# A change to a kernel

A Trainium2 kernel in Tile for eight cores. Each change is traced through the code before it is run; then its result is given, and at the end why.

## The inputs

From the reference program:

~~~python
kernel_name = 'mk_sandwich_d1_jaxref_r4_d6cbc8'
~~~

The reference program's inputs, by name, type and shape, before any split over the cores:

~~~text
L0_attn_x: bfloat16 [4, 1024, 256]
L0_attn_W_in: bfloat16 [512, 256]
L0_attn_conv_w: bfloat16 [256, 3]
L0_attn_W_x: bfloat16 [96, 256]
L0_attn_W_dt: bfloat16 [256, 64]
L0_attn_b_dt: bfloat16 [256]
L0_attn_A_log: bfloat16 [256, 16]
L0_attn_D_param: bfloat16 [256]
L0_attn_W_C: bfloat16 [256, 16]
L0_attn_W_out: bfloat16 [256, 256]
L0_ffn_gate_w: bfloat16 [8, 256]
L0_ffn_W1: bfloat16 [8, 256, 1024]
L0_ffn_b1: bfloat16 [8, 1024]
L0_ffn_W2: bfloat16 [8, 1024, 256]
L0_ffn_b2: bfloat16 [8, 256]
L0_ffn_sW1: bfloat16 [256, 1024]
L0_ffn_sb1: bfloat16 [1024]
L0_ffn_sW2: bfloat16 [1024, 256]
L0_ffn_sb2: bfloat16 [256]
~~~

## The kernel

This version passes the check below.

~~~python
from concourse import mybir
import concourse.bass as bass
from concourse.replica_groups import get_hbm_peer, logical_to_physical_core_id
from concourse.kernels.custom_comms.operand import get_peer_info
from concourse.libnrt import PhysicalAddress
F32 = mybir.dt.float32
BF = mybir.dt.bfloat16
ALU = mybir.AluOpType
AF = mybir.ActivationFunctionType
POOL = mybir.EngineType.Pool
ENG = mybir.EngineType
T, D, N, R, H, F, E = 1024, 256, 16, 64, 256, 1024, 8
L = 512
NCH = T // L
HL = L // 2
TB = HL // 128
KS = 3
C = 96
EPS = 1e-5
DTEPS = 1e-5
def input_shard_spec():
    return {
        "L0_attn_x": (("core_a", "core_b"), None, None),
        "L0_attn_W_dt": ("hbm", None),
        "L0_attn_b_dt": ("hbm",),
        "L0_attn_A_log": ("hbm", None),
        "L0_attn_D_param": ("hbm",),
        "L0_attn_W_C": ("hbm", None),
    }
def rank_pa(arm, r):
    base = arm.logical - arm.logical % 8
    phys = logical_to_physical_core_id(base + r, arm.node_id_4)
    return PhysicalAddress.from_phys(phys % 128, node_id=arm.node_id_4)
def kernel(tc, ins, outs):
    nc = tc.nc
    from contextlib import ExitStack
    with ExitStack() as ctx:
        _body(ctx, tc, nc, ins, outs)
def _body(ctx, tc, nc, ins, outs):
    I = lambda n: ins["L0_attn_" + n]
    G = lambda n: ins["L0_ffn_" + n]
    V, S, P_, PE = nc.vector, nc.scalar, nc.gpsimd, nc.tensor
    cst = ctx.enter_context(tc.sbuf_pool(name="cst", bufs=1))
    drm = ctx.enter_context(tc.tile_pool(name="drm", bufs=1, space=bass.MemoryType.DRAM))
    wk = ctx.enter_context(tc.sbuf_pool(name="wk", bufs=2))
    ps = ctx.enter_context(tc.psum_pool(name="ps", bufs=1))
    def psum(tag, shape, dt=F32):
        return ps.tile(shape, dt, name=tag, tag=tag, bufs={"w": 4, "bx": 2, "ss": 1, "acc": 1}[tag])
    spid = nc.sync.partition_id()
    sh = spid % 2
    x = I("x")[0]
    xt = wk.tile([128, 8, D], BF, name="xt", tag="p4", bufs=4)
    xv = x.rearrange("(j p) d -> p j d", p=128)
    nc.sync.dma_start(out=xt[:, 0:3], in_=xv[:, 0:3])
    nc.scalar.dma_start(out=xt[:, 3:5], in_=xv[:, 3:5])
    win = cst.tile([128, 4, D], BF, name="win")
    Win = I("W_in")
    cw = cst.tile([128, 2, 3], BF, name="cw")
    wxd = cst.tile([64, D], BF, name="wxd")
    wxb = cst.tile([16, D], BF, name="wxb")
    wxc = cst.tile([16, D], BF, name="wxc")
    wdt = cst.tile([128, R], BF, name="wdt")
    wc = cst.tile([128, N], BF, name="wc")
    vec = cst.tile([128, 2], BF, name="vec")
    alog = cst.tile([128, N], BF, name="alog")
    gw = cst.tile([8, H], BF, name="gw")
    nc.sync.dma_start(out=cw[:], in_=I("conv_w").rearrange("(k p) j -> p k j", p=128))
    nc.scalar.dma_start(out=win[:], in_=Win.rearrange("(k p) d -> p k d", p=128))
    wout = cst.tile([128, 2, D], BF, name="wout")
    nc.scalar.dma_start(out=wout[:], in_=I("W_out").rearrange("(k p) d -> p k d", p=128))
    nc.scalar.dma_start(out=alog[:], in_=I("A_log")[:, :])
    nc.sync.dma_start(out=wdt[:], in_=I("W_dt")[:, :])
    nc.sync.dma_start(out=wc[:], in_=I("W_C")[:, :])
    nc.sync.dma_start(out=wxd[:], in_=I("W_x")[0:64, :])
    nc.scalar.dma_start(out=wxb[:], in_=I("W_x")[64:80, :])
    nc.sync.dma_start(out=wxc[:], in_=I("W_x")[80:96, :])
    nc.sync.dma_start(out=xt[:, 5:8], in_=xv[:, 5:8])
    nc.sync.dma_start(out=gw[:], in_=G("gate_w")[:, :])
    with nc.allow_non_contiguous_dma(reason="per-partition vectors"):
        nc.sync.dma_start(out=vec[:, 0:1], in_=I("b_dt")[:].rearrange("(p o) -> p o", o=1))
        nc.sync.dma_start(out=vec[:, 1:2], in_=I("D_param")[:].rearrange("(p o) -> p o", o=1))
    xres = cst.tile([128, NCH, TB, D], BF, name="xres")
    for c in range(NCH):
        nc.sync.dma_start(
            out=xres[:, c],
            in_=x[bass.ds(sh * HL + c * L, HL), :].rearrange("(j p) d -> p j d", p=128))
    yr = cst.tile([128, NCH, HL], BF, name="yr")
    b1 = cst.tile([8, E, 128], BF, name="b1")
    nc.sync.dma_start(out=b1[:], in_=G("b1").rearrange("e (k f) -> k e f", k=8))
    sb1 = cst.tile([8, 128], BF, name="sb1")
    nc.sync.dma_start(out=sb1[:], in_=G("sb1").rearrange("(k f) -> k f", k=8))
    b2 = cst.tile([8, H], BF, name="b2")
    nc.sync.dma_start(out=b2[0:8], in_=G("b2")[:, :])
    sb2 = cst.tile([1, H], BF, name="sb2")
    nc.sync.dma_start(out=sb2[:], in_=G("sb2").rearrange("(o f) -> o f", o=1))
    sw1 = cst.tile([128, 2, F], BF, name="sw1")
    nc.sync.dma_start(out=sw1[:], in_=G("sW1").rearrange("(k p) f -> p k f", p=128))
    sw2 = cst.tile([128, 8, H], BF, name="sw2")
    nc.sync.dma_start(out=sw2[:], in_=G("sW2").rearrange("(k p) f -> p k f", p=128))
    wpd = drm.tile([NCH, 2 * E, HL], BF, name="wpd")
    big = drm.tile([NCH, 128, 8, TB, D], BF, name="big")
    w1 = cst.tile([128, E, 2, F], BF, name="w1")
    w2 = cst.tile([128, E, 8, H], BF, name="w2")
    def load_experts(es, after=None):
        for e in es:
            for dst, src in ((w1[:, e], G("W1")[e].rearrange("(k p) f -> p k f", p=128)),
                             (w2[:, e], G("W2")[e].rearrange("(k p) f -> p k f", p=128))):
                d = nc.sync.dma_start(out=dst, in_=src)
                if after is not None:
                    tc.add_manual_dep(d.ins, after.ins.name,
                                      mybir.DependencyInfo(mybir.DependencyClass.Sync, mybir.DependencyReason.DATA),
                                      reason="keeps the queues free for the exchange")
    load_experts(range(4))
    ident = cst.tile([128, 128], BF, name="ident")
    xnT = wk.tile([128, 2, T + 2], BF, name="xnT", tag="xnT", bufs=1)
    mhalf = cst.tile([128, 8], F32, name="mhalf")
    cmx = cst.tile([1, NCH], mybir.dt.int32, name="cmx")
    one1 = cst.tile([128, 1], F32, name="one1")
    zr = cst.tile([1, 128], BF, name="zr")
    tri = cst.tile([128, 128], BF, name="tri")
    ones = cst.tile([128, 128], BF, name="ones")
    io = cst.tile([128, C], F32, name="io")
    iop = cst.tile([128, 1], F32, name="iop")
    iob = cst.tile([128, C], BF, name="iob")
    sl = cst.tile([128, N], BF, name="sl")
    mv = cst.tile([128, 8, 2], F32, name="mv")
    rs = cst.tile([128, 8], F32, name="rs")
    cwf = cst.tile([128, 2, 3], F32, name="cwf")
    dg = cst.tile([128, 2, 3, 128], BF, name="dg")
    wcv = wk.tile([128, 2, 2, 3, 128], BF, name="wcv", tag="Pm", bufs=1)
    wdtT = cst.tile([64, 128], BF, name="wdtT")
    wcT = cst.tile([16, 128], BF, name="wcT")
    wbg = cst.tile([128, 48], BF, name="wbg")
    wbT = wbg[:, 0:32].rearrange("p (k n) -> p k n", k=2)
    gT = wbg[:, 32:48].rearrange("p (k n) -> p k n", k=2)
    wdc = cst.tile([128, 2, 2, 128], BF, name="wdc")
    vecf = cst.tile([128, 2], F32, name="vecf")
    xs = cst.tile([128, 2, T], BF, name="xs")
    sp = cst.tile([128, T], F32, name="sp")
    sz = cst.tile([128, NCH, TB, D], BF, name="sz")
    wzT = cst.tile([128, 2, D], BF, name="wzT")
    woT = cst.tile([128, 2, D], BF, name="woT")
    gsn = cst.tile([128, 8], F32, name="gsn")
    bT = cst.tile([128, 72], F32, name="bT")
    sb1T = bT[:, 64:72]
    def ln_stats(in_ap, mv_ap):
        st = wk.tile([128, 6], F32, name="st", tag="st", bufs=8)
        V.bn_stats(out=st[:], in_=in_ap)
        V.bn_aggr(out=mv_ap, in_=st[:])
    def rstd(out_ap, var_ap, eps=EPS):
        w = out_ap.shape[1]
        ve = wk.tile([128, 8], F32, name="ve", tag="ve", bufs=4)
        P_.tensor_scalar(out=ve[:, 0:w], in0=var_ap, scalar1=eps, scalar2=None, op0=ALU.add)
        P_.tensor_tensor(out=out_ap, in0=ve[:, 0:w], in1=mhalf[:, 0:w], op=ALU.pow)
    def attn_xn(lo_, hi_):
        for j in range(lo_, hi_):
            V.tensor_scalar(out=xt[:, j], in0=xt[:, j], scalar1=mv[:, j, 0:1], scalar2=rs[:, j:j + 1],
                            op0=ALU.subtract, op1=ALU.mult)
    def attn_tr(lo_, hi_, copy=None):
        j = lo_
        while j < hi_:
            w = min(2, hi_ - j)
            pt = psum("w", [128, 2, 256])
            for hb in range(2):
                for i in range(w):
                    PE.matmul(pt[:, hb, i * 128:(i + 1) * 128], xt[:, j + i, hb * 128:(hb + 1) * 128], ident[:],
                              start=True, stop=True)
            (copy or S.copy)(xnT[:, :, 1 + j * 128:1 + (j + w) * 128], pt[:, :, 0:w * 128])
            j += w
    na = cst.tile([128, N], F32, name="na")
    nab = cst.tile([128, N], F32, name="nab")
    def xs_mm(pt, t0, w, k, lo_=0, hi_=6):
        for i in range(lo_, hi_):
            hb, j = i // 3, i % 3
            PE.matmul(pt, wcv[:, hb, k, j], xnT[:, hb, t0 + j:t0 + j + w], start=i == 0, stop=i == 5)
    def tanh_(pt, w=512):
        e_ = wk.tile([128, 512], F32, name="sil", tag="f2k", bufs=4)
        S.activation(e_[:, 0:w], pt, AF.Tanh)
        return e_[:, 0:w]
    def silu_mult(out, pt, e_):
        V.scalar_tensor_tensor(out=out, in0=e_, scalar=1.0, in1=pt, op0=ALU.add, op1=ALU.mult)
    def dt_mm(t0, w):
        pt = psum("w", [128, 512])
        for k in range(2):
            PE.matmul(pt[:, 0:w], wdc[:, k, 0], xs[:, k, t0:t0 + w], start=k == 0, stop=k == 1)
        return pt
    def sp_in(pt, w):
        m = wk.tile([128, 512], F32, name="spm", tag="f2k", bufs=4)
        V.tensor_scalar(out=m[:, 0:w], in0=pt[:, 0:w], scalar1=vecf[:, 0:1], scalar2=40.0, op0=ALU.add, op1=ALU.min)
        return m
    def sp_exp(m, w):
        S.activation(m[:, 0:w], m[:, 0:w], AF.Exp)
    def sp_ln(m, w):
        S.activation(m[:, 0:w], m[:, 0:w], AF.Ln, bias=one1[:])
    def sp_out(pt, m, t0, w):
        V.scalar_tensor_tensor(out=sp[:, t0:t0 + w], in0=pt[:, 0:w], scalar=vecf[:, 0:1], in1=m[:, 0:w], op0=ALU.add, op1=ALU.max)
    def tr_weight(src, dst, sc):
        pt = psum("w", [128, 512])
        for hb in range(2):
            for k in range(2):
                PE.matmul(pt[:, hb * 256 + k * 128:hb * 256 + (k + 1) * 128], src(k, hb), ident[:], start=True, stop=True)
        S.activation(dst[:], pt[:].rearrange("p (h e) -> p h e", h=2), AF.Copy, scale=sc)
    def z_mm(c):
        pt = psum("acc" if c else "w", [128, 512])
        for tb in range(TB):
            for hb in range(2):
                PE.matmul(pt[:, tb * 256:(tb + 1) * 256],
                          xnT[:, hb, bass.ds(ph * HL + (1 + c * L + tb * 128), 128)],
                          wzT[:, hb], start=hb == 0, stop=hb == 1)
        return pt
    out_v = outs[0].rearrange("b (c h j p) d -> p b h c j d", c=NCH, h=2, p=128)
    out_w = outs[0].rearrange("b (c q p) d -> p b c q d", c=NCH, p=128)
    Ans = {}
    Us = {}
    G_ = [(0, n, 0, L // 2) for n in range(KS)] + [(0, n, L // 2, L) for n in range(KS)]
    G_ += [(0, n, 0, L) for n in range(KS, N)]
    S1 = len(G_)
    G_ += [(1, n, 0, L) for n in range(N)]
    def exps(lo_, hi_):
        for s in range(lo_, hi_):
            c, n, a, b = G_[s]
            if a == 0:
                Ans[c, n] = wk.tile([128, L], F32, name="An", tag="An", bufs=16)
            S.activation(Ans[c, n][:, a:b], sp[:, c * L + a:c * L + b], AF.Exp, bias=nab[:, n:n + 1], scale=na[:, n:n + 1])
    def prep_b(c, a=0, b=L):
        pt = psum("w", [128, 512])
        for q in range(a // 128, b // 128):
            for k in range(2):
                PE.matmul(pt[:, q * 16:(q + 1) * 16], xs[:, k, c * L + q * 128:c * L + (q + 1) * 128], wbT[:, k],
                          start=k == 0, stop=k == 1)
        return pt
    def prep_b2(c, pt, a=0, b=L):
        if a == 0:
            Us[c, "bt"] = wk.tile([128, L // 128, N], BF, name="bt", tag="bt", bufs=2)
        Us[c, "btq"] = b
        q0, q1 = a // 128, b // 128
        V.tensor_copy(Us[c, "bt"][:, q0:q1], pt[:, q0 * 16:q1 * 16].rearrange("p (q n) -> p q n", n=N))
    def prep_u(c, a=0, b=L, ev=None):
        if a == 0:
            Us[c, "u"] = wk.tile([128, L], BF, name="u", tag="u", bufs=1)
            Us[c, "uT"] = wk.tile([128, L // 128, 128], BF, name="uT", tag="uT", bufs=2)
        u, uT = Us[c, "u"], Us[c, "uT"]
        V.scalar_tensor_tensor(out=u[:, a:b], in0=sp[:, c * L + a:c * L + b], scalar=DTEPS,
                               in1=xs[:, bass.ds(vh, 1), c * L + a:c * L + b].rearrange("p o t -> p (o t)"),
                               op0=ALU.add, op1=ALU.mult)
        pt = psum("w", [128, 512])
        for q in range(a // 128, b // 128):
            PE.matmul(pt[:, q * 128:(q + 1) * 128], u[:, q * 128:(q + 1) * 128], ident[:], start=True, stop=True)
        (ev or S.copy)(uT[:, a // 128:b // 128], pt[:, a:b].rearrange("p (q d) -> p q d", d=128))
    def prep_c(c):
        pt = psum("w", [128, 512])
        for k in range(2):
            PE.matmul(pt[:], wdc[:, k, 1], xs[:, k, c * L:(c + 1) * L], start=k == 0, stop=k == 1)
        cb = wk.tile([128, L], BF, name="cb", tag="cb", bufs=2)
        S.copy(cb[:], pt[:])
        Us[c, "cb"] = cb
    def diag(s):
        if ("dg", s) in Us or s >= len(G_):
            return
        c, n, a, b = G_[s]
        q0, q1 = a // 128, b // 128
        dgb = Us["dg", s] = wk.tile([128, L // 128, 128], BF, name="dgb", tag="dgb", bufs=4)
        P_.affine_select(out=dgb[:, q0:q1], in_=Us[c, "bt"][:, q0:q1, n:n + 1].to_broadcast([128, q1 - q0, 128]),
                         compare_op=ALU.is_equal, fill=0.0, base=0,
                         pattern=[[0, q1 - q0], [-1, 128]], channel_multiplier=1)
    def heat(pt, k):
        for _ in range(k):
            PE.matmul(pt[:], ident[:], xnT[:, 0, 0:512], start=True, stop=True)
    def bx_mm(s, hot=None):
        diag(s)
        c, n, a, b = G_[s]
        bx = Us["bx", s] = psum("bx", [128, L])
        heat(bx, 1 if hot is None else hot)
        for q in range(a // 128, b // 128):
            PE.matmul(bx[:, q * 128:(q + 1) * 128], Us[c, "uT"][:, q], Us["dg", s][:, q], start=True, stop=True)
    def ss_zero(ss):
        PE.matmul(ss[:], zr[:], ones[0:1, 0:1].to_broadcast([1, L]), start=True, stop=False)
    def scan_pe(s, ss, hot=None):
        c, n, a, b = G_[s]
        def acc():
            PE.matmul(ss[:, a:b], ident[:], Us.pop(("sn", s))[:, a:b], start=c == 1 and n == 0, stop=n == N - 1)
        if n == N - 1:
            acc()
        if s + 2 < len(G_):
            bx_mm(s + 2, hot)
        if n < N - 1:
            acc()
    def scan_dve(s):
        c, n, a, b = G_[s]
        sn = Us["sn", s] = wk.tile([128, L], BF, name="sn", tag="sn", bufs=3)
        Us["last"] = V.tensor_tensor_scan(out=sn[:, a:b], data0=Ans[c, n][:, a:b], data1=Us["bx", s][:, a:b],
                             initial=0.0 if c == 0 and a == 0 else sl[:, n:n + 1], op0=ALU.mult, op1=ALU.add)
        if c + 1 < NCH and b < L:
            P_.tensor_copy(sl[:, n:n + 1], sn[:, b - 1:b])
        if s + 3 < len(G_) and Us.get((G_[s + 3][0], "btq"), 0) >= G_[s + 3][3]:
            diag(s + 3)
        if c + 1 < NCH and b == L:
            P_.tensor_copy(sl[:, n:n + 1], sn[:, b - 1:b])
    def scan_y(c, ss):
        cb = Us[c, "cb"]
        y = wk.tile([128, 2, HL], BF, name="y", tag="y", bufs=2)
        for i, hh in ((0, 1 - vh), (1, vh)):
            t1 = wk.tile([128, HL], F32, name="t1", tag="f2k", bufs=4)
            V.tensor_tensor(out=t1[:], in0=ss[:, bass.ds(hh * HL, HL)], in1=cb[:, bass.ds(hh * HL, HL)], op=ALU.mult)
            V.scalar_tensor_tensor(out=y[:, i], in0=xs[:, bass.ds(vh, 1), bass.ds(hh * HL + c * L, HL)].rearrange("p o t -> p (o t)"),
                                   scalar=vecf[:, 1:2], in1=t1[:], op0=ALU.mult, op1=ALU.add)
            yield y
    def route(c, y, st):
        x1 = wk.tile([128, TB, H], F32, name="x1", tag="x1", bufs=2)
        hi = wk.tile([128, TB, H], BF, name="hi", tag="hi", bufs=2)
        xh = wk.tile([128, TB, H], BF, name="xh", tag="xh", bufs=1)
        lo = wk.tile([128, TB, H], BF, name="lo", tag="lo", bufs=1)
        gt = wk.tile([128, TB, H], F32, name="gt", tag="f2k", bufs=4)
        mv1 = wk.tile([128, 2, TB, 2], F32, name="mv1", tag="mv1", bufs=2)
        rs1 = wk.tile([128, 2, TB], F32, name="rs1", tag="rs1", bufs=2)
        pt = psum("w", [128, 512])
        if c == 0:
            heat(pt, 4)
        for tb in range(TB):
            PE.matmul(pt[:, tb * 256:(tb + 1) * 256], y[:, 1, tb * 128:(tb + 1) * 128], woT[:, bass.ds(ph, 1)].rearrange("p o d -> p (o d)"), start=True, stop=False)
            PE.matmul(pt[:, tb * 256:(tb + 1) * 256], yr[:, c, tb * 128:(tb + 1) * 128], woT[:, bass.ds(1 - ph, 1)].rearrange("p o d -> p (o d)"), start=False, stop=True)
        yield "proj"
        V.tensor_tensor(out=gt[:], in0=pt[:].rearrange("p (j d) -> p j d", j=TB), in1=sz[:, c], op=ALU.mult)
        for tb in range(TB):
            ln_stats(gt[:, tb], mv1[:, 0, tb])
        rstd(rs1[:, 0], mv1[:, 0, :, 1])
        yield "ln1"
        for tb in range(TB):
            V.tensor_scalar(out=gt[:, tb], in0=gt[:, tb], scalar1=mv1[:, 0, tb, 0:1], scalar2=rs1[:, 0, tb:tb + 1],
                            op0=ALU.subtract, op1=ALU.mult)
        V.tensor_tensor(out=xh[:], in0=gt[:], in1=xres[:, c], op=ALU.add)
        V.tensor_tensor(out=x1[:], in0=gt[:], in1=xres[:, c], op=ALU.add)
        xT = wk.tile([128, 2, 2, HL], BF, name="xT", tag="xT", bufs=1)
        def transp(src, dst, hot=0):
            pt = psum("w", [128, 512])
            if c == 0:
                heat(pt, hot)
            for hb in range(2):
                for tb in range(TB):
                    o = hb * HL + tb * 128
                    PE.matmul(pt[:, o:o + 128], src[:, tb, hb * 128:(hb + 1) * 128], ident[:], start=True, stop=True)
            S.copy(dst, pt[:].rearrange("p (k t) -> p k t", k=2))
        transp(xh, xT[:, 0], 6)
        V.tensor_tensor(out=lo[:], in0=x1[:], in1=xh[:], op=ALU.subtract)
        yield "xh"
        transp(lo, xT[:, 1], 1)
        for tb in range(TB):
            ln_stats(x1[:, tb], mv1[:, 1, tb])
        rstd(rs1[:, 1], mv1[:, 1, :, 1])
        yield "lo"
        pl = psum("w", [128, 512])
        for tb in range(TB):
            i = 0
            for src in range(2):
                for hb in range(2):
                    PE.matmul(pl[:, tb * 8:(tb + 1) * 8], xT[:, src, hb, tb * 128:(tb + 1) * 128], gT[:, hb],
                              start=i == 0, stop=i == 3)
                    i += 1
        lg = wk.tile([128, TB, E], F32, name="lg", tag="lg", bufs=2)
        for tb in range(TB):
            V.scalar_tensor_tensor(out=lg[:, tb], in0=gsn[:], scalar=mv1[:, 1, tb, 0:1], in1=pl[:, tb * 8:(tb + 1) * 8],
                                   op0=ALU.mult, op1=ALU.add)
        m8 = wk.tile([128, TB, 8], F32, name="m8", tag="m8", bufs=2)
        i8 = wk.tile([128, TB, 8], mybir.dt.uint16, name="i8", tag="i8", bufs=2)
        for tb in range(TB):
            V.max(out=m8[:, tb], in_=lg[:, tb])
            V.max_index(out=i8[:, tb], in_max=m8[:, tb], in_values=lg[:, tb])
        mk = wk.tile([128, 2, TB, E], F32, name="mk", tag="mk", bufs=2)
        mb = wk.tile([128, TB, E], BF, name="mb", tag="mb", bufs=2)
        V.tensor_tensor(out=mk[:], in0=io[:, 0:8].unsqueeze(1).unsqueeze(1).to_broadcast([128, 2, TB, E]),
                        in1=i8[:, :, 0:2].rearrange("p j k -> p k j").unsqueeze(3).to_broadcast([128, 2, TB, E]), op=ALU.is_equal)
        V.tensor_tensor(out=mb[:], in0=mk[:, 0], in1=mk[:, 1], op=ALU.add)
        yield "mb"
        pp = psum("w", [128, 512])
        if c == 0:
            heat(pp, 1)
        for tb in range(TB):
            PE.matmul(pp[:, tb * 8:(tb + 1) * 8], tri[:], mb[:, tb], start=True, stop=tb == 0)
            for q in range(tb):
                PE.matmul(pp[:, tb * 8:(tb + 1) * 8], ones[:], mb[:, q], start=False, stop=q == tb - 1)
        for tb in range(TB):
            PE.matmul(pp[:, TB * 8:TB * 8 + 8], ones[:], mb[:, tb], start=tb == 0, stop=tb == TB - 1)
        for tb in range(TB):
            V.tensor_scalar(out=hi[:, tb], in0=x1[:, tb], scalar1=mv1[:, 1, tb, 0:1], scalar2=rs1[:, 1, tb:tb + 1],
                            op0=ALU.subtract, op1=ALU.mult)
        hT = wk.tile([128, 2, HL], BF, name="hT", tag="hT", bufs=2)
        transp(hi, hT[:], 0)
        st["hT"] = hT
        big_ = wk.tile([128, TB, E], F32, name="big_", tag="big_", bufs=2)
        V.tensor_scalar(out=big_[:], in0=mb[:], scalar1=-1024.0, scalar2=1024.0, op0=ALU.mult, op1=ALU.add)
        pos = wk.tile([128, TB, E], F32, name="pos", tag="pos", bufs=2)
        V.tensor_tensor(out=pos[:], in0=pp[:, 0:TB * 8].rearrange("p (j e) -> p j e", e=E), in1=big_[:], op=ALU.add)
        Pm = wk.tile([128, TB, E, C], BF, name="Pm", tag="Pm", bufs=1)
        wp = wk.tile([128, TB, 2, E], BF, name="wp", tag="wp", bufs=2)
        wtb, posb = wp[:, :, 0], wp[:, :, 1]
        V.tensor_copy(posb, pos[:])
        for hf in range(2):
            V.tensor_tensor(
                out=Pm[:, :, 4 * hf:4 * hf + 4], in0=iob[:].unsqueeze(1).unsqueeze(1).to_broadcast([128, TB, 4, C]),
                in1=posb[:, :, 4 * hf:4 * hf + 4].unsqueeze(3).to_broadcast([128, TB, 4, C]), op=ALU.is_equal)
        V.tensor_reduce(out=cmx[:, c:c + 1], in_=pp[0:1, TB * 8:TB * 8 + 8], op=ALU.max, axis=mybir.AxisListType.X)
        df = wk.tile([128, TB], F32, name="df", tag="df", bufs=2)
        V.tensor_tensor(out=df[:], in0=m8[:, :, 0], in1=m8[:, :, 1], op=ALU.subtract)
        V.tensor_tensor(out=df[:], in0=df[:], in1=rs1[:, 1], op=ALU.mult)
        th = wk.tile([128, TB], F32, name="th", tag="th", bufs=2)
        S.activation(th[:], df[:], AF.Tanh, scale=0.5)
        yield "th"
        wa = wk.tile([128, TB, 2], F32, name="wa", tag="wa", bufs=2)
        V.tensor_scalar(out=wa[:, :, 0], in0=th[:], scalar1=0.5, scalar2=0.5, op0=ALU.mult, op1=ALU.add)
        V.tensor_scalar(out=wa[:, :, 1], in0=th[:], scalar1=-0.5, scalar2=0.5, op0=ALU.mult, op1=ALU.add)
        for tb in range(TB):
            V.tensor_scalar(out=mk[:, 0, tb], in0=mk[:, 0, tb], scalar1=wa[:, tb, 0:1], scalar2=None, op0=ALU.mult)
            V.scalar_tensor_tensor(out=wtb[:, tb], in0=mk[:, 1, tb], scalar=wa[:, tb, 1:2], in1=mk[:, 0, tb],
                                   op0=ALU.mult, op1=ALU.add)
        yield "pm"
        xg = wk.tile([128, 2, E, C], BF, name="xg", tag="xg", bufs=2)
        for hf in range(2):
            for hb in range(2):
                pt = psum("w", [128, 512])
                if c == 0 and hf == 0 and hb == 0:
                    heat(pt, 4)
                for tb in range(TB):
                    PE.matmul(pt[:, 0:4 * C], hi[:, tb, hb * 128:(hb + 1) * 128], Pm[:, tb, 4 * hf:4 * hf + 4],
                              start=tb == 0, stop=tb == TB - 1)
                (V.tensor_copy if hb and c else S.copy)(xg[:, hb, 4 * hf:4 * hf + 4], pt[:, 0:4 * C].rearrange("p (e c) -> p e c", e=4))
        wT = wk.tile([2 * E, HL], BF, name="wT", tag="wT", bufs=2)
        pt = psum("w", [128, 512])
        for tb in range(TB):
            PE.matmul(pt[0:2 * E, tb * 128:(tb + 1) * 128], wp[:, tb].rearrange("p k e -> p (k e)"), ident[:], start=True, stop=True)
        S.copy(wT[:], pt[0:2 * E, 0:HL])
        nc.sync.dma_start(out=wpd[c], in_=wT[:])
        pwb = [wk.tile([C, 2, 4, HL], BF, name="pwb", tag="p4", bufs=4) for _ in range(2)]
        for hf in range(2):
            src = wpd[c].rearrange("(k e) t -> k e t", k=2)[:, 4 * hf:4 * hf + 4].rearrange("k e t -> k (e t)")
            nc.sync.dma_start(out=pwb[hf][:].rearrange("p k e t -> p k (e t)"),
                              in_=src.unsqueeze(0).to_broadcast([C, 2, 4 * HL]))
        st.update(x1=x1, xg=xg, Pm=Pm, hi=hi, posb=posb, wtb=wtb, wtT=wT, pwb=pwb)
        yield "xg"
    def shared_units(c, st):
        u = []
        st["sg"] = sg = {}
        def w1u(f2):
            if f2 == 0:
                sg["t"] = wk.tile([128, 8, HL], BF, name="sg", tag="p4", bufs=4)
            pt = psum("w", [128, 512])
            for f in range(2):
                fb = 2 * f2 + f
                for hb in range(2):
                    PE.matmul(pt[:, f * HL:(f + 1) * HL], sw1[:, hb, fb * 128:(fb + 1) * 128], st["hT"][:, hb],
                              start=hb == 0, stop=hb == 1)
            for f in range(2):
                fb = 2 * f2 + f
                S.activation(sg["t"][:, fb], pt[:, f * HL:(f + 1) * HL], AF.Gelu, bias=sb1T[:, fb:fb + 1])
        def w2u(tb, fh):
            if tb == 0 and fh == 0:
                st["accp"] = psum("ss" if c else "acc", [128, TB, H])
                PE.matmul(st["accp"][:], ones[0:1, :], sb2[:].unsqueeze(1).to_broadcast([1, TB, H]), start=True, stop=False)
            for fb in range(4 * fh, 4 * fh + 4):
                PE.matmul(st["accp"][:, tb], sg["t"][:, fb, tb * 128:(tb + 1) * 128], sw2[:, fb], start=False, stop=False)
        return ([(0.55, lambda f2=f2: w1u(f2)) for f2 in range(4)], [(0.55, lambda tb=tb, fh=fh: w2u(tb, fh)) for tb in range(TB) for fh in range(2)])
    def expert_units(c, st):
        hgs, yss = {}, {}
        def b2m():
            for tb in range(TB):
                PE.matmul(st["accp"][:, tb], st["wtT"][0:E, tb * 128:(tb + 1) * 128], b2[:], start=False, stop=False)
        def smu(e):
            if e == 0:
                st["Sm"] = wk.tile([C, E, HL], BF, name="Sm", tag="p4", bufs=4)
            V.scalar_tensor_tensor(out=st["Sm"][:, e], in0=st["pwb"][e // 4][:, 1, e % 4], scalar=iop[0:C, 0:1], in1=st["pwb"][e // 4][:, 0, e % 4],
                                   op0=ALU.is_equal, op1=ALU.mult)
        def A(e, f4):
            if f4 == 0:
                hgs[e] = wk.tile([128, 8, C], BF, name="hg", tag="hg", bufs=2)
            hg = hgs[e]
            pt = psum("w", [128, 512])
            pb = c == 0 and e < 2
            if pb:
                PE.matmul(pt[:, 0:4 * C], b1[:, e], ident[0:8, 4 * f4:4 * f4 + 4].unsqueeze(2).to_broadcast([8, 4, C]),
                          start=True, stop=False)
            for f in range(4):
                fb = 4 * f4 + f
                for hb in range(2):
                    PE.matmul(pt[:, f * C:(f + 1) * C], w1[:, e, hb, fb * 128:(fb + 1) * 128], st["xg"][:, hb, e],
                              start=hb == 0 and not pb, stop=hb == 1 and (f == 3 or not pb))
            if pb:
                S.activation(hg[:, 4 * f4:4 * f4 + 4], pt[:, 0:4 * C].rearrange("p (f c) -> p f c", f=4), AF.Gelu)
                return
            if c == 0:
                for f in range(4):
                    q = e * 8 + 4 * f4 + f
                    S.activation(hg[:, 4 * f4 + f], pt[:, f * C:(f + 1) * C], AF.Gelu, bias=bT[:, q:q + 1])
                return
            hp = wk.tile([128, 4, C], F32, name="hp", tag="f2k", bufs=4)
            V.tensor_tensor(out=hp[:], in0=pt[:, 0:4 * C].rearrange("p (f c) -> p f c", f=4), op=ALU.add,
                            in1=bT[:, e * 8 + 4 * f4:e * 8 + 4 * f4 + 4].unsqueeze(2).to_broadcast([128, 4, C]))
            S.activation(hg[:, 4 * f4:4 * f4 + 4], hp[:], AF.Gelu)
        pys = {}
        def B0(e):
            py = pys[e] = psum("w", [128, 512])
            for fb in range(4):
                PE.matmul(py[0:C, 0:H], hgs[e][:, fb], w2[:, e, fb], start=fb == 0, stop=False)
        def B(e):
            py = pys[e]
            for fb in range(4, 8):
                PE.matmul(py[0:C, 0:H], hgs[e][:, fb], w2[:, e, fb], start=False, stop=fb == 7)
            ys = yss[e] = wk.tile([C, H], BF, name="ys", tag="ys", bufs=2)
            S.copy(ys[:], py[0:C, 0:H])
        def Dm(e):
            for tb in range(TB):
                PE.matmul(st["accp"][:, tb], st["Sm"][:, e, tb * 128:(tb + 1) * 128], yss[e][:], start=False,
                          stop=e == E - 1 and tb == TB - 1)
        u = {}
        for e in range(E):
            u["A%d0" % e] = (0.45, lambda e=e: A(e, 0))
            u["A%d1" % e] = (0.45, lambda e=e: A(e, 1))
            u["b%d" % e] = (0.55, lambda e=e: B0(e))
            u["B%d" % e] = (0.55, lambda e=e: B(e))
            u["D%d" % e] = (0.3, lambda e=e: Dm(e))
            u["S%d" % e] = (0, lambda e=e: smu(e))
        u["b"] = (0.2, b2m)
        return u
    class Fill:
        def __init__(self):
            self.q = []
        def __call__(self, us):
            while self.q and us > 0.2:
                cost, fn = self.q.pop(0)
                fn()
                us -= cost
            return us
    def overflow(cnt, st):
        with tc.If(cnt > C, preferred_fallthrough_block=False):
            overflow_chunk(st)
    def overflow_chunk(st):
        with tc.For_i(0, E) as e:
            posr = wk.tile([128, TB], BF, name="posr", tag="posr", bufs=1)
            V.tensor_copy(posr[:].unsqueeze(2), st["posb"][:, :, bass.ds(e, 1)])
            with tc.For_i(1, -(-HL // C)) as r_:
                V.tensor_scalar(out=posr[:], in0=posr[:], scalar1=float(-C), scalar2=None, op0=ALU.add)
                Pr = wk.tile([128, TB, C], BF, name="Pr", tag="lo", bufs=1)
                V.tensor_tensor(out=Pr[:], in0=iob[:].unsqueeze(1).to_broadcast([128, TB, C]),
                                in1=posr[:].unsqueeze(2).to_broadcast([128, TB, C]), op=ALU.is_equal)
                pt = psum("w", [128, 512])
                for hb in range(2):
                    for tb in range(TB):
                        PE.matmul(pt[:, hb * C:(hb + 1) * C], st["hi"][:, tb, hb * 128:(hb + 1) * 128], Pr[:, tb],
                                  start=tb == 0, stop=tb == TB - 1)
                xr = wk.tile([128, 2, C], BF, name="xr", tag="xr", bufs=1)
                V.tensor_copy(xr[:], pt[:, 0:2 * C].rearrange("p (k c) -> p k c", k=2))
                pt = psum("w", [128, 512])
                for tb in range(TB):
                    PE.matmul(pt[0:C, tb * 128:(tb + 1) * 128], Pr[:, tb], ident[:], start=True, stop=True)
                for tb in range(TB):
                    PE.matmul(pt[0:C, HL:HL + 8], Pr[:, tb], st["wtb"][:, tb], start=tb == 0, stop=tb == TB - 1)
                Sr = wk.tile([C, HL], BF, name="Sr", tag="xh", bufs=1)
                wr = wk.tile([C, 8], F32, name="wr", tag="wr", bufs=1)
                V.tensor_copy(Sr[:], pt[0:C, 0:HL])
                V.tensor_copy(wr[:], pt[0:C, HL:HL + 8])
                wr1 = wk.tile([C, 1], F32, name="wr1", tag="wr1", bufs=1)
                V.tensor_copy(wr1[:], wr[:, bass.ds(e, 1)])
                hg = wk.tile([128, 8, C], BF, name="hgo", tag="hgo", bufs=1)
                for f4 in range(2):
                    pt = psum("w", [128, 512])
                    PE.matmul(pt[:, 0:4 * C], b1[:, bass.ds(e, 1)].rearrange("p o f -> p (o f)"),
                              ident[0:8, 4 * f4:4 * f4 + 4].unsqueeze(2).to_broadcast([8, 4, C]), start=True, stop=False)
                    for f in range(4):
                        fb = 4 * f4 + f
                        for hb in range(2):
                            PE.matmul(pt[:, f * C:(f + 1) * C],
                                      w1[:, bass.ds(e, 1), hb, fb * 128:(fb + 1) * 128].rearrange("p o f -> p (o f)"),
                                      xr[:, hb], start=False, stop=hb == 1 and f == 3)
                    S.activation(hg[:, 4 * f4:4 * f4 + 4], pt[:, 0:4 * C].rearrange("p (f c) -> p f c", f=4), AF.Gelu)
                py = psum("w", [128, 512])
                for fb in range(8):
                    PE.matmul(py[0:C, 0:H], hg[:, fb], w2[:, bass.ds(e, 1), fb].rearrange("p o f -> p (o f)"),
                              start=fb == 0, stop=fb == 7)
                ys = wk.tile([C, H], BF, name="yso", tag="u", bufs=1)
                S.activation(ys[:], py[0:C, 0:H], AF.Copy, scale=wr1[:])
                for tb in range(TB):
                    PE.matmul(st["accp"][:, tb], Sr[:, tb * 128:(tb + 1) * 128], ys[:], start=False, stop=False)
    def final(c, st):
        x1, acc = st["x1"], [st["accp"][:, tb] for tb in range(TB)]
        mv2 = wk.tile([128, TB, 2], F32, name="mv2", tag="mv2", bufs=2)
        rs2 = wk.tile([128, TB], F32, name="rs2", tag="rs2", bufs=2)
        ob = wk.tile([128, TB, H], BF, name="ob", tag="ob", bufs=2)
        of = wk.tile([128, TB, H], F32, name="of", tag="f2k", bufs=4)
        st["ob"] = ob
        for tb in range(TB):
            ln_stats(acc[tb], mv2[:, tb])
        rstd(rs2[:], mv2[:, :, 1])
        yield
        for tb in range(TB):
            V.tensor_scalar(out=of[:, tb], in0=acc[tb], scalar1=mv2[:, tb, 0:1], scalar2=rs2[:, tb:tb + 1],
                            op0=ALU.subtract, op1=ALU.mult)
            V.tensor_tensor(out=ob[:, tb], in0=of[:, tb], in1=x1[:, tb], op=ALU.add)
    def exchange(cc, send_y, send_o):
        for arm in tc.SwitchCoreId([POOL], n=128):
            r = arm.logical % 8
            h = r & 1
            if send_y is not None:
                c, y = send_y
                p = get_hbm_peer(arm.pa)
                cc.remote_dma(yr[:, c], y[:, 0], remote_sem=cc.sems[c], pid=p.peer_pid,
                              routing_id=p.peer_routing_id, dma_engine_mask=p.peer_dma_mask)
            if send_o is not None:
                c, ob = send_o
                sem = cc.sems[NCH + c]
                if r != 0:
                    p = get_peer_info(arm.pa, rank_pa(arm, 0))
                    cc.remote_dma(big[c, :, r], ob[:], remote_sem=sem, pid=p.peer_pid,
                                  routing_id=p.peer_routing_id, dma_engine_mask=p.peer_dma_mask)
                else:
                    tot = sum(bin(get_peer_info(rank_pa(arm, q), arm.pa).peer_dma_mask).count("1") for q in range(1, 8))
                    cc.wait_inc(sem, tot, acquire=[big[c, :, 1:]])
        if send_y is not None:
            cc.wait_inc(cc.sems[send_y[0]], 16, acquire=[yr[:, send_y[0]]])
    def final_last(c, st):
        x1, acc = st["x1"], [st["accp"][:, tb] for tb in range(TB)]
        mv2 = wk.tile([128, TB, 2], F32, name="mv2", tag="mv2", bufs=2)
        rs2 = wk.tile([128, TB], F32, name="rs2", tag="rs2", bufs=2)
        nb = wk.tile([128, 1], F32, name="nb", tag="nb", bufs=1)
        ob = st["ob"] = wk.tile([128, TB, H], BF, name="ob", tag="ob", bufs=2)
        of = wk.tile([128, TB, H], F32, name="of", tag="f2k", bufs=4)
        ln_stats(acc[0], mv2[:, 0])
        rstd(rs2[:, 0:1], mv2[:, 0:1, 1])
        ln_stats(acc[1], mv2[:, 1])
        rstd(rs2[:, 1:2], mv2[:, 1:2, 1])
        V.tensor_scalar(out=of[:, 0], in0=acc[0], scalar1=mv2[:, 0, 0:1], scalar2=rs2[:, 0:1], op0=ALU.subtract, op1=ALU.mult)
        V.tensor_tensor(out=ob[:, 0], in0=of[:, 0], in1=x1[:, 0], op=ALU.add)
        V.scalar_tensor_tensor(out=nb[:], in0=mv2[:, 1, 0:1], scalar=-1.0, in1=rs2[:, 1:2], op0=ALU.mult, op1=ALU.mult)
        S.activation(of[:, 1], acc[1], AF.Identity, bias=nb[:], scale=rs2[:, 1:2])
        yield
        V.tensor_tensor(out=ob[:, 1], in0=of[:, 1], in1=x1[:, 1], op=ALU.add)
    def send_block(cc, c, ob, tb):
        for arm in tc.SwitchCoreId([POOL], n=128):
            r = arm.logical % 8
            sem = cc.sems[NCH + c + tb]
            if r != 0:
                p = get_peer_info(arm.pa, rank_pa(arm, 0))
                cc.remote_dma(big[c, :, r, tb], ob[:, tb], remote_sem=sem, pid=p.peer_pid,
                              routing_id=p.peer_routing_id, dma_engine_mask=p.peer_dma_mask)
            else:
                tot = sum(bin(get_peer_info(rank_pa(arm, q), arm.pa).peer_dma_mask).count("1") for q in range(1, 8))
                cc.wait_inc(sem, tot, acquire=[big[c, :, 1:, tb]])
    def store_own(c, ob, tb):
        o = outs[0].rearrange("b (c h j p) d -> c j p b h d", c=NCH, h=2, p=128)[c, tb]
        with tc.If(spid == 0):
            nc.sync.dma_start(out=o[:, 0, 0], in_=ob[:, tb])
    def store_block(c, tb):
        o = outs[0].rearrange("b (c h j p) d -> c j p b h d", c=NCH, h=2, p=128)[c, tb]
        v = big[c, :, :, tb].rearrange("p (b h) d -> p b h d", h=2)
        with tc.If(spid == 0):
            nc.sync.dma_start(out=o[:, :, 1], in_=v[:, :, 1])
            nc.sync.dma_start(out=o[:, 1:4, 0], in_=v[:, 1:4, 0])
    def store(c, ob):
        o = outs[0].rearrange("b (c q p) d -> c p b q d", c=NCH, p=128)[c]
        with tc.If(spid == 0):
            nc.sync.dma_start(out=o[:, 0, 0:TB], in_=ob[:])
            nc.sync.dma_start(out=o[:, 0, TB:], in_=big[c, :, 1])
            for b in range(1, 4):
                nc.sync.dma_start(out=o[:, b], in_=big[c, :, 2 * b:2 * b + 2].rearrange("p h j d -> p (h j) d"))
    with tc.manual_schedule(engines={ENG.PE, ENG.Activation, ENG.DVE, ENG.Pool}):
        warm = wk.tile([128, 512], BF, name="warm", tag="y", bufs=2)
        V.memset(warm[:], 0.5)
        vh = nc.vector.partition_id() % 2
        ph = nc.tensor.partition_id() % 2
        wps = psum("acc", [128, 512])
        def warmup(k):
            for i in range(k):
                PE.matmul(wps[:], warm[:, 0:128], warm[:], start=True, stop=True)
        warmup(8)
        P_.memset(ident[:], 1.0)
        P_.affine_select(out=ident[:], in_=ident[:], compare_op=ALU.is_equal, fill=0.0, base=0,
                         pattern=[[-1, 128]], channel_multiplier=1)
        P_.memset(xnT[:, :, 0:1], 0.0)
        P_.memset(xnT[:, :, T + 1:T + 2], 0.0)
        P_.memset(mhalf[:], -0.5)
        P_.memset(one1[:], 1.0)
        P_.memset(zr[:], 0.0)
        P_.memset(ones[:], 1.0)
        P_.memset(tri[:], 1.0)
        P_.affine_select(out=tri[:], in_=tri[:], compare_op=ALU.is_gt, fill=0.0, base=0,
                         pattern=[[1, 128]], channel_multiplier=-1)
        P_.iota(io[:], [[1, C]], base=0, channel_multiplier=0, allow_small_or_imprecise_dtypes=True)
        P_.tensor_copy(iob[:], io[:])
        P_.iota(iop[:], [[0, 1]], base=0, channel_multiplier=1, allow_small_or_imprecise_dtypes=True)
        S.preload_act_table_set("exp_and_others")
        S.activation(na[:], alog[:], AF.Exp)
        for j in range(3):
            ln_stats(xt[:, j], mv[:, j])
        rstd(rs[:, 0:3], mv[:, 0:3, 1])
        for j in range(3, 5):
            ln_stats(xt[:, j], mv[:, j])
        rstd(rs[:, 3:5], mv[:, 3:5, 1])
        V.tensor_copy(cwf[:], cw[:])
        def wconv(k):
            for j in range(3):
                V.tensor_scalar(out=dg[:, k, j], in0=ident[:], scalar1=cwf[:, k, j:j + 1], scalar2=0.5, op0=ALU.mult, op1=ALU.mult)
        def wconv_mm(k):
            for hb in range(2):
                pt = psum("w", [128, 512])
                PE.matmul(pt[:, 0:384], win[:, k, hb * 128:(hb + 1) * 128], dg[:, k], start=True, stop=True)
                S.copy(wcv[:, hb, k], pt[:, 0:384].rearrange("p (j e) -> p j e", j=3))
        wconv(0)
        attn_xn(0, 3)
        wconv(1)
        attn_xn(3, 5)
        ptw = psum("ss", [128, 512])
        PE.matmul(ptw[0:64, 0:128], wdt[:], ident[:], start=True, stop=True)
        PE.matmul(ptw[0:16, 128:256], wc[:], ident[:], start=True, stop=True)
        S.copy(wdtT[:], ptw[0:64, 0:128])
        S.copy(wcT[:], ptw[0:16, 128:256])
        pz = psum("bx", [128, 512])
        for hb in range(2):
            for k in range(2):
                PE.matmul(pz[:, hb * 256 + k * 128:hb * 256 + (k + 1) * 128], win[:, 2 + k, hb * 128:(hb + 1) * 128], ident[:],
                          start=True, stop=True)
        wconv_mm(0)
        attn_tr(0, 2)
        attn_tr(2, 3)
        ptw = psum("ss", [128, 512])
        for k in range(2):
            PE.matmul(ptw[:, k * 256:k * 256 + 128], wxd[:, k * 128:(k + 1) * 128], wdtT[:], start=True, stop=True)
            PE.matmul(ptw[:, k * 256 + 128:k * 256 + 256], wxc[:, k * 128:(k + 1) * 128], wcT[:], start=True, stop=True)
        wconv_mm(1)
        ln_stats(xt[:, 5], mv[:, 5])
        attn_tr(3, 5, V.tensor_copy)
        S.copy(wdc[:], ptw[:].rearrange("p (k j d) -> p k j d", k=2, j=2))
        V.tensor_copy(vecf[:], vec[:])
        V.tensor_scalar(out=na[:], in0=na[:], scalar1=-1.0, scalar2=None, op0=ALU.mult)
        V.tensor_scalar(out=nab[:], in0=na[:], scalar1=DTEPS, scalar2=None, op0=ALU.mult)
        W2 = L // 2
        pa, ta = [], []
        def conv0(k, a):
            pa.append(psum("w", [128, 512]))
            xs_mm(pa[-1][:, 0:W2], a, W2, k)
            ta.append(tanh_(pa[-1][:, 0:W2], W2))
        def silu0(i):
            silu_mult(xs[:, i % 2, (i // 2) * W2:(i // 2 + 1) * W2], pa[i][:, 0:W2], ta[i])
        conv0(0, 0)
        silu0(0)
        conv0(1, 0)
        S.activation(wzT[:], pz[:].rearrange("p (h e) -> p h e", h=2), AF.Copy, scale=0.5)
        ln_stats(xt[:, 6], mv[:, 6])
        silu0(1)
        ptw = psum("acc", [128, 512])
        PE.matmul(ptw[:, 256:272], wxb[:, 0:128], ident[0:16, 0:16], start=True, stop=True)
        PE.matmul(ptw[:, 272:288], wxb[:, 128:256], ident[0:16, 0:16], start=True, stop=True)
        PE.matmul(ptw[:, 288:296], gw[:, 0:128], ident[0:8, 0:8], start=True, stop=True)
        PE.matmul(ptw[:, 296:304], gw[:, 128:256], ident[0:8, 0:8], start=True, stop=True)
        S.copy(wbg[:], ptw[:, 256:304])
        conv0(0, W2)
        ln_stats(xt[:, 7], mv[:, 7])
        rstd(rs[:, 5:8], mv[:, 5:8, 1])
        silu0(2)
        conv0(1, W2)
        S.preload_act_table_set("natural_log_exp_and_others")
        pda = dt_mm(0, W2)
        pb = prep_b(0, 0, W2)
        ma = sp_in(pda, W2)
        silu0(3)
        prep_b2(0, pb, 0, W2)
        sp_exp(ma, W2)
        sp_ln(ma, W2)
        for s in range(KS):
            diag(s)
        pdb = dt_mm(W2, W2)
        pb = prep_b(0, W2, L)
        mb_ = sp_in(pdb, W2)
        prep_b2(0, pb, W2, L)
        sp_exp(mb_, W2)
        exps_q = [0]
        def ex(k):
            exps(exps_q[0], exps_q[0] + k)
            exps_q[0] += k
        ss = psum("ss", [128, L])
        def hot(k):
            for _ in range(k):
                PE.matmul(ss[:], warm[:, 0:128], warm[:], start=True, stop=True)
        hot(7)
        attn_xn(5, 8)
        sp_out(pda, ma, 0, W2)
        prep_u(0, 0, W2, V.tensor_copy)
        ex(1)
        sp_ln(mb_, W2)
        ex(2)
        sp_out(pdb, mb_, W2, W2)
        hot(2)
        bx_mm(0, 0)
        bx_mm(1, 0)
        ss_zero(ss)
        scan_dve(0)
        scan_pe(0, ss, 0)
        prep_u(0, W2, L)
        ex(2)
        scan_dve(1)
        scan_pe(1, ss, 0)
        scan_dve(2)
        scan_pe(2, ss, 0)
        ex(2)
        xs1 = [psum("w", [128, 512]) for _ in range(2)]
        cc = None
        for s in range(KS, S1):
            n = s - KS
            scan_dve(s)
            scan_pe(s, ss, 0 if n < 8 else 1)
            if n == 0:
                attn_tr(5, 8)
                ex(KS + 10 - exps_q[0])
            p = s - KS - 1
            if 0 <= p < 6:
                xs_mm(xs1[p // 3][:], L, L, p // 3, 2 * (p % 3), 2 * (p % 3) + 2)
            if n == 5:
                ptz0 = z_mm(0)
            if n == 6:
                S.preload_act_table_set("exp_and_others")
                e0 = tanh_(xs1[0][:])
                e1 = tanh_(xs1[1][:])
                ez0 = tanh_(ptz0[:])
                ex(KS + 14 - exps_q[0])
            if n == 9:
                silu_mult(xs[:, 0, L:2 * L], xs1[0][:], e0)
                silu_mult(xs[:, 1, L:2 * L], xs1[1][:], e1)
                ptd = dt_mm(L, L)
                S.preload_act_table_set("softplus")
                S.activation(sp[:, L:2 * L], ptd[:], AF.Softplus, bias=vecf[:, 0:1])
                S.preload_act_table_set("exp_and_others")
                ptb = prep_b(1)
                ex(S1 - exps_q[0])
            if n == 10:
                pt = psum("w", [128, 512])
                PE.matmul(pt[:, 64:72], sb1[:], ident[0:8, 0:8], start=True, stop=True)
                for e in range(E):
                    PE.matmul(pt[:, e * 8:(e + 1) * 8], b1[:, e], ident[0:8, 0:8], start=True, stop=True)
                for hb in range(2):
                    PE.matmul(pt[:, 72:80], ones[:], gT[:, hb], start=hb == 0, stop=hb == 1)
                S.copy(bT[:], pt[:, 0:72])
                S.activation(gsn[:], pt[:, 72:80], AF.Copy, scale=-1.0)
            if n == 11:
                silu_mult(sz[:, 0], ptz0[:].rearrange("p (j d) -> p j d", j=TB), ez0.rearrange("p (j d) -> p j d", j=TB))
                prep_b2(1, ptb)
                cc = ctx.enter_context(
                    tc.collective(replica_groups=[list(range(8))], shared_outs=[yr[:], big[:]], sems=2 * NCH + 1))
            if n == 12:
                prep_c(0)
            if n == 13:
                prep_u(1)
                tr_weight(lambda k, hb: wout[:, k, hb * 128:(hb + 1) * 128], woT, 1.0)
                ex(6)
        yg = scan_y(0, ss)
        y0 = next(yg)
        diag(S1 + 3)
        exchange(cc, (0, y0), None)
        next(yg)
        f0, f1 = {}, {}
        ss1 = psum("ss", [128, L])
        fill = Fill()
        pend = []
        nx = [0]
        def flush(hot=None):
            while pend:
                scan_pe(S1 + pend.pop(0), ss1, hot)
        def scans(k):
            for _ in range(k):
                if nx[0] < N:
                    scan_dve(S1 + nx[0])
                    pend.append(nx[0])
                    nx[0] += 1
        scans(1)
        load_experts(range(4, E), after=Us["last"])
        ex(6)
        nsc = {"proj": 0, "ln1": 1, "xh": 0, "lo": 1, "mb": 0, "th": 0, "pm": 0, "xg": 0}
        u0, u1 = expert_units(0, f0), expert_units(1, f1)
        sa0, sb0 = shared_units(0, f0)
        sa1, sb1_ = shared_units(1, f1)
        def pick(u, o):
            return [u[k] for k in o.split()]
        for lab in route(0, y0, f0):
            if lab == "xg":
                for _, fn in pick(u0, "A00 A01"):
                    fn()
            flush()
            if lab in ("ln1", "lo"):
                scans(1)
            if lab == "th":
                silu_mult(sz[:, 1], ptz1[:].rearrange("p (j d) -> p j d", j=TB), ez1.rearrange("p (j d) -> p j d", j=TB))
            if lab == "pm":
                scans(1)
            if lab == "xg":
                scans(1)
            if lab == "proj":
                ptz1 = z_mm(1)
            if lab == "xh":
                ex(2)
            if lab == "lo":
                ex(len(G_) - exps_q[0])
            if lab == "mb":
                S.preload_act_table_set("gelu_and_others")
                ez1 = tanh_(ptz1[:])
        rest = "S0 b0 B0 A20 A21 S1 S2 S3 b1 B1 D0"
        for e in range(3, E):
            rest += " A%d0 A%d1 b%d B%d D%d" % (e, e, e - 1, e - 1, e - 2)
        q0 = pick(u0, "A10 A11") + sa0 + pick(u0, "b0 B0 A20 A21 b1 B1") + sb0[0:1] + pick(u0, "A30")
        q0 += sb0[1:2] + pick(u0, "A31 S0 b2") + sb0[2:3] + pick(u0, "D0 B2 S1 A40") + sb0[3:4] + pick(u0, "A41 D1 S2 b3 B3 b D2 S3")
        for e in range(5, E):
            q0 += pick(u0, "A%d0 A%d1 b%d B%d D%d S%d" % (e, e, e - 1, e - 1, e - 2, e - 1))
        q0 += pick(u0, "S7")
        fill.q = q0 + pick(u0, "b7 B7") + sa1[0:1] + pick(u0, "D6") + sa1[1:2] + pick(u1, "A00 A01") + [(0, lambda: overflow(cnt0, f0))] + pick(u0, "D7") + sb1_[0:1]
        fill(0.9)
        flush(0)
        cr = 0
        while nx[0] < N:
            scans(1)
            cr = min(0.3, fill(0.62 + cr) or 0)
            flush(0)
            if nx[0] == 9:
                prep_c(1)
        cnt0 = nc.values_load(cmx[0:1, 0:1], min_val=0, max_val=HL)
        yg = scan_y(1, ss1)
        y1 = next(yg)
        exchange(cc, (1, y1), None)
        next(yg)
        fill(1.6)
        fl = {"proj": 0, "ln1": 4.8, "xh": 1.0, "lo": 2.4, "mb": 2.9, "th": 1.0, "pm": 0.8, "xg": 0}
        for lab in route(1, y1, f1):
            fill(fl[lab])
        fill(100)
        rest = ""
        for e in range(3, E):
            rest += " A%d0 A%d1 S%d b%d B%d D%d" % (e, e, e - 1, e - 1, e - 1, e - 2)
        fill.q = sa1[2:3] + pick(u1, "A10 A11") + sa1[3:4] + pick(u1, "b0 B0 A20 A21") + sb1_[1:2] + pick(u1, "b1 B1 S0 S1 b D0")
        cnts = []
        fill.q += [(0, lambda: cnts.append(nc.values_load(cmx[0:1, 1:2], min_val=0, max_val=HL)))]
        fill.q += sb1_[2:3] + pick(u1, rest + " S7 b7 B7 D6") + sb1_[3:4] + [(0, lambda: overflow(cnts[0], f1))] + pick(u1, "D7")
        fill(2.2)
        fin = final(0, f0)
        next(fin)
        fill(1.6)
        next(fin, None)
        exchange(cc, None, (0, f0["ob"]))
        fill(100)
        fin = final_last(1, f1)
        next(fin)
        send_block(cc, 1, f1["ob"], 0)
        for _ in fin:
            pass
    store(0, f0["ob"])
    with tc.manual_schedule(engines={ENG.SP, ENG.Pool}):
        store_own(1, f1["ob"], 0)
        store_own(1, f1["ob"], 1)
        send_block(cc, 1, f1["ob"], 1)
        store_block(1, 0)
        store_block(1, 1)
~~~

## The check

Each version is built for the chip and then run in the instruction-level simulator with its race detector on. The run must end, and the outputs must be finite and agree with the reference within bounds. A version can fail by a data race, a semaphore race, a deadlock, NaN or inf, wrong values, a read of memory that it has not written, or a refusal by the build. The simulator fills memory that was never written with NaN and refuses most reads of bytes that still belong to an earlier tile. Tile gives a tile its slot at its first write; tiles of one tag take their slots in the order in which the code first writes them, while other ready work may be reordered; a deadlock over slots is found when the kernel is built.

## Change 1, to the kernel above

~~~diff
--- before.py
+++ after.py
@@ -905,7 +905,7 @@
         for e in range(5, E):
             q0 += pick(u0, "A%d0 A%d1 b%d B%d D%d S%d" % (e, e, e - 1, e - 1, e - 2, e - 1))
         q0 += pick(u0, "S7")
-        fill.q = q0 + pick(u0, "b7 B7") + sa1[0:1] + pick(u0, "D6") + sa1[1:2] + pick(u1, "A00 A01") + [(0, lambda: overflow(cnt0, f0))] + pick(u0, "D7") + sb1_[0:1]
+        fill.q = q0 + pick(u0, "b7 B7") + sa1[0:1] + pick(u0, "D6") + sa1[1:2] + pick(u1, "A00 A01") + sb1_[0:1]
         fill(0.9)
         flush(0)
         cr = 0
@@ -928,11 +928,15 @@
         rest = ""
         for e in range(3, E):
             rest += " A%d0 A%d1 S%d b%d B%d D%d" % (e, e, e - 1, e - 1, e - 1, e - 2)
-        fill.q = sa1[2:3] + pick(u1, "A10 A11") + sa1[3:4] + pick(u1, "b0 B0 A20 A21") + sb1_[1:2] + pick(u1, "b1 B1 S0 S1 b D0")
-        cnts = []
-        fill.q += [(0, lambda: cnts.append(nc.values_load(cmx[0:1, 1:2], min_val=0, max_val=HL)))]
-        fill.q += sb1_[2:3] + pick(u1, rest + " S7 b7 B7 D6") + sb1_[3:4] + [(0, lambda: overflow(cnts[0], f1))] + pick(u1, "D7")
-        fill(2.2)
+        cnt1 = nc.values_load(cmx[0:1, 1:2], min_val=0, max_val=HL)
+        def both():
+            overflow(cnt0, f0)
+            overflow(cnt1, f1)
+        fill.q = sa1[2:3] + pick(u1, "A10 A11") + sa1[3:4] + pick(u1, "b0") + [(0, both)] + pick(u0, "D7") + pick(u1, "S0 S1 B0")
+        fill(100)
+        fill.q = pick(u1, "A20 A21") + sb1_[1:2] + pick(u1, "b1 B1 b D0") + sb1_[2:3] + pick(u1, rest + " S7 b7 B7 D6") + sb1_[3:4]
+        fill.q += pick(u1, "D7")
+        fill(0.6)
         fin = final(0, f0)
         next(fin)
         fill(1.6)
~~~

### Trace

1. The diff, in order.
   - Hunk 1: the last `fill.q` of chunk 0 loses `overflow(cnt0, f0)` and `pick(u0, "D7")`. `sb1_[0:1]` now follows `A00 A01` of chunk 1. Touched: PSUM tags `acc` (accp of chunk 0), `ss` (accp of chunk 1) and `w`.
   - Hunk 2a: `cnt1` is loaded at once from `cmx[0:1, 1:2]`; the list `cnts` goes.
   - Hunk 2b: `both()` holds the two overflow calls. It runs after `b0` of chunk 1, then come `D7` of chunk 0 and `S0 S1 B0` of chunk 1, all drained by `fill(100)`. Touched, among others: tags `w`, `p4`, `ys`, `hg`, `lo`, `xh`, `u`, `hgo`, `posr`.
   - Hunk 2c: the rest of chunk 1 is requeued without an overflow before its `D7`.
   - Hunk 2d: `fill(2.2)` becomes `fill(0.6)`.

2. Hunk 1: can the shorter tail be popped too early? The queue prefix up to `A01` is unchanged, so each earlier `fill` pops the same units. `A00` reads `st["xg"]`, which `route` sets only in `st.update(...)` before its last label, whose budget is 0. The tail therefore runs in the `fill(100)` after the route loop. `sb1_[0]` is `w2u(0, 0)` and reads `sg["t"]` blocks 0..3, written by `sa1[0]` and `sa1[1]`, both earlier in the queue. This place is in order.

3. Is the `ss` bank free for the accp of chunk 1? `psum("ss" if c else "acc", ...)` with bufs 1 needs `ss1` finished. `yg = scan_y(1, ss1)` and the second `next(yg)` precede route 1, so all readers of `ss1` are already issued, and Tile waits on their release. Accp of chunk 0 sits in `acc`, another bank, so both can stay open together.

4. Is chunk 0 complete before `final(0, f0)`? `final` reads `st["accp"]` of chunk 0. `D7` of u0, with `stop=e == E - 1 and tb == TB - 1`, is in the queue drained by the new `fill(100)`, which precedes `fin = final(0, f0)`. Its overflow runs before that `D7`. No contribution to chunk 0 is lost or late.

5. Does overflow of chunk 1 add onto a started accumulator? Its last matmul is `PE.matmul(st["accp"][:, tb], ..., start=False, stop=False)`. `w2u(0, 0)` opened the bank with `ones[0:1, :]` against `sb2` broadcast over `[1, TB, H]`, `start=True`: 128 partitions by 512 columns. The Trainium skill's PSUM page says a matmul without `first_mm` adds where the bit is set, and that opening matmul sets all 512 columns. No later matmul in that bank has `start=True`: `b2m`, `Dm` and the other `w2u` trips all use `start=False`. Moving overflow ahead of D0..D7 changes only the order of the sum.

6. Inputs of `overflow(cnt1, f1)`: `posb`, `hi` and `wtb` come from `st.update(...)` in route 1; `accp` comes from step 3. `cnt1` reads `cmx` column 1, written by `V.tensor_reduce(out=cmx[:, c:c + 1], ...)` at c=1 in route 1, which the code has passed. `cnt0` was loaded before route 1 and its value stays a live register for longer; two counts live together is small growth, and the printed lines show no limit being reached. `hi` and `wp` have bufs 2, so the chunk 0 copies survive. `cnt0` and `cnt1` are locals bound before `both` runs.

7. `w` slots: does holding `py` across the branches starve them? `B0(0)` opens `py`, and its reader `S.copy(ys[:], py[0:C, 0:H])` comes only after `both` and `D7`. One overflow body writes `w` tiles five times: dispatch, transpose, two Gelu halves, `py`. That is ten over the two calls. With one of 4 slots held, three remain. The first is read by `V.tensor_copy(xr...)`, the second by the copies to `Sr` and `wr`, each Gelu half by its activation, the inner `py` by the scaled copy to `ys`. Each is released without anything from the outer `py`. Would strict rotation block on the fourth? Slots are taken from a pool of free ones and no printed line demands rotation; three free slots serve the sequence. This closes on the free pool, with a little residual doubt about the loop.

8. Is the held group in `py` damaged by overflow's `start=True` matmuls? By the PSUM page `first_mm` clears only its own bank's bits. Each `[128, 512]` F32 tile is 2048 bytes, exactly one bank, and live tiles never share one. `B(0)` then adds blocks 4..7 onto intact bits.

9. `p4`, bufs 4. Chunk 0 used pwb, pwb, sg, Sm. S3 and S7 of u0 end the two pwb tiles and the last `sb0` ends sg, so chunk 1's sg, pwb, pwb take those three. The fourth slot is Sm of chunk 0, read until `D7`. Is Sm of chunk 1 written before that? The queue is `[(0, both)] + pick(u0, "D7") + pick(u1, "S0 S1 B0")`: `D7` precedes `S0`. DVE at `S0` waits for PE at `D7`. `D7` needs only `ys` of expert 7 and the old Sm, both already produced. No cycle.

10. `ys`, bufs 2: chunk 0's `ys[7]` lives to `D7`; `B0` of chunk 1 writes after it, then `B1`, then `D0` frees one before `B2`. `hg`, bufs 2: e=0 and e=1 of chunk 1 fill both, since `B7` of u0 ended the last old one. Overflow uses `hgo`. `A20` is the first to want a third and comes after `B0`, which ends e=0; `A30` follows `B1`. Both close.

11. Tags `lo`, `xh` and `u`, bufs 1, in overflow: route 1's `lo` ends in its second `transp`, its `xh` in the subtraction, and `prep_u(1)` is long past. Between the two overflow calls, `Pr`, `Sr`, `yso`, `posr`, `xr`, `wr` are rewritten only after in-loop readers. No fault.

12. Unit coverage of chunk 1: A0..A2 explicit, A3..A7 in `rest`; S0, S1 early, S2..S6 in `rest`, S7 explicit; b and B for 0, 1, then 2..6, then 7; D0, D1..D5, D6, D7; `b` once; `sa1` 0..3; `sb1_` 0..3. Each runs once. `sb1_[1]` needs sg blocks 4..7 from `sa1[2]` and `sa1[3]`, both earlier.

13. Hunk 2d: `fill(0.6)` pops `A20` (0.45) and stops at 0.15. `next(fin)`, `fill(1.6)` and `next(fin, None)` follow, then the exchange and `fill(100)` drain the rest before `final_last(1, f1)`. Exchange and send order on Pool, and all semaphores of `cc`, are untouched.

14. Weighing: slot order, start bits, unit coverage and producers all close. The riskiest new access is the `py` group of `b0`, held across two conditional loop nests that rewrite tag `w`; the three other slots and the separate banks close it. The Sm hazard is closed by `D7` standing before `S0`. The forecast is a pass, with a slot deadlock at build as the chief residual risk.

Verdict before the run: it passes the check (chance of passing: 80 in 100).

### Result

The version deadlocked.

~~~text
concourse.bass_interp.DeadlockException: Deadlock detected!
Tile w_2048 (needed by I-2018, BassTileConditionalBlock from kernel.py::532) is waiting for a slot of tag 'w' (without tag= or offset=, a tile's tag is its name) of pool 'ps' (bufs=4); only 1 of that tag's slots is held (by w_2013), but this control-flow block can't start until as many are free as its body uses.
If the tiles on a line above must be live at the same time, raise bufs= for their tag or give some of them another tag.
Core 0, ins I-2102, BassTileConditionalBlock from kernel.py::532 deadlocked waiting for instruction I-2036, BassTileBranchHintPlaceholder from kernel.py::538 to start in instruction I-2102
Core 0, ins I-2102, BassTileConditionalBlock from kernel.py::532 deadlocked waiting for instruction I-2077, InstActivation from kernel.py::572 to start in instruction I-2102
Core 0, ins I-2102, BassTileConditionalBlock from kernel.py::532 deadlocked waiting for instruction I-2099, InstActivation from kernel.py::578 to start in instruction I-2102
Core 0, ins I-2102, BassTileConditionalBlock from kernel.py::532 deadlocked waiting for instruction I-2090, InstMatmult from kernel.py::575 to start in instruction I-2102
Core 0, ins I-2102, BassTileConditionalBlock from kernel.py::532 deadlocked waiting for instruction I-2024, BassTileBranchHintPlaceholder from kernel.py::535 to start in instruction I-2102
Core 0, ins I-2102, BassTileConditionalBlock from kernel.py::532 deadlocked waiting for instruction I-2065, InstTensorCopy from kernel.py::560 to start in instruction I-2102
Core 0, ins I-2102, BassTileConditionalBlock from kernel.py::532 deadlocked waiting for instruction I-2021, BassTileBranchHintPlaceholder from kernel.py::535 to start in instruction I-2102
Core 0, ins I-2102, BassTileConditionalBlock from kernel.py::532 deadlocked waiting for instruction I-2062, InstTensorCopy from kernel.py::557 to start in instruction I-2102
[cut]
~~~

## Trying a fix

The message says that the conditional block of `overflow` cannot start: tile w_2048 needs tag 'w' (bufs=4), and w_2013 holds one slot. Such a block starts only when as many slots of tag 'w' are free as its body uses, up to `bufs`. `overflow_chunk` writes five 'w' tiles per body, so all four must be free. The change queues `pick(u1, "b0") + [(0, both)]`, with `B0` behind `both`. w_2013 is thus likely the `py` of `B0(0)`, whose only reader, `S.copy(ys[:], py[0:C, 0:H])` in `B(0)`, is issued later on engines held to code order. Three free slots never become four. The repair can be to finish that reader before `both`. Moving `B0` up does so and keeps `b0` and `both` in place. No other printed overflow call has an open `w` tile. The message is cut.

~~~diff
--- before.py
+++ after.py
@@ -933,5 +933,5 @@
             overflow(cnt0, f0)
             overflow(cnt1, f1)
-        fill.q = sa1[2:3] + pick(u1, "A10 A11") + sa1[3:4] + pick(u1, "b0") + [(0, both)] + pick(u0, "D7") + pick(u1, "S0 S1 B0")
+        fill.q = sa1[2:3] + pick(u1, "A10 A11") + sa1[3:4] + pick(u1, "b0 B0") + [(0, both)] + pick(u0, "D7") + pick(u1, "S0 S1")
         fill(100)
         fill.q = pick(u1, "A20 A21") + sb1_[1:2] + pick(u1, "b1 B1 b D0") + sb1_[2:3] + pick(u1, rest + " S7 b7 B7 D6") + sb1_[3:4]
~~~

With `B0` before `both`, every `w` tile has its last reader issued, so the four slots can become free. The earlier `B0` writes `ys` while `ys` of expert 7 still waits for `D7`; `D6` of chunk 0 has released the other of two slots, so no cycle appears. `b1` and `B1` still follow `D7`, and `S0` still follows it for the `p4` slot. The remaining risk is a hidden fault, such as two live counts inside nested loops; a pass is clearly likelier. Chance of passing: 87 in 100.

The patched version passed the check.

The pass confirms that issuing `B0` before `both` ends the build's deadlock; the patched version was not run on a chip. It cures the fault for the check and keeps both overflow calls together. It gives up only the split of `b0` from `B0` around `both`. Moving `b0` behind `both` would likely serve as well. The message names the holder only by its number, but the patch moves nothing except `B(0)`, and `py` is the only `w` tile still open when `both` comes. The pass therefore bears out that `w_2013` is that `py`.

## Why change 1 failed

The rule that decides the case is printed in the message: "this control-flow block can't start until as many are free as its body uses". Five `w` tiles in the body exceed `"w": 4`, yet the first kernel builds with the same body, so the block asks for four slots at most. In that kernel each `overflow` stood where every opened `py` had already passed its `B`, and each `A` tile its Gelu.

On a chip. The build stops while the instructions are being ordered, so no program exists and nothing reaches a chip.

The trace in hindsight. Step 7 is the false one. It found the held `py`, the four slots and the five body tiles, then closed on "Slots are taken from a pool of free ones and no printed line demands rotation; three free slots serve the sequence." It assumed that a conditional body takes its slots one at a time, as straight-line code does. Nothing it checked supported that for a block entered as one unit.

Step 14 repeats the error by counting the three other slots among the closing facts. Step 8 is right that separate banks protect the group, but that bears on values and not on slots. The counts of five and ten in step 7 are correct.

To carry over. When a control-flow block moves between the unit that opens a PSUM tile that its body does not use and the unit that last reads it, compare the slots of that tag that the body uses, up to `bufs`, with those free on entry. Reuse within the body does not help while a held tile's last reader comes after the block.
